# A change to a kernel

A Trainium2 kernel in raw Bass. Each change is traced through the code before it is run; then its result is given, and at the end why.

## The inputs

From the reference program:

~~~python
kernel_name = 'mk_adj_preln_d4_adj_r2_574c8e'
~~~

The reference program's inputs, by name, type and shape:

~~~text
x: float32 [4096, 128]
adj: float32 [4096, 4096]
L0_gnn_W: float32 [128, 128]
L0_gnn_a: float32 [64]
L1_gnn_W_self: float32 [128, 128]
L1_gnn_W_neigh: float32 [128, 128]
L2_gnn_W_msg: float32 [128, 128]
L2_gnn_b_msg: float32 [128]
L2_gnn_W_ih: float32 [384, 128]
L2_gnn_W_hh: float32 [384, 128]
L2_gnn_b_ih: float32 [384]
L2_gnn_b_hh: float32 [384]
L3_gnn_embed: float32 [128, 128]
L3_gnn_layer: float32 [256, 128]
L3_gnn_embed_bias: float32 [128]
L3_gnn_layer_bias: float32 [128]
~~~

## The kernel

This version passes the check below. Parts that the changes do not touch are left out, as marked.

~~~python
import concourse.bass as bass
from concourse import mybir
from contextlib import ExitStack
P = 128
N = 4096
D = 128
NT = N // P
TG = 4
NG = NT // TG
GW = TG * P
HEADS = 4
HD = D // HEADS
SPLIT = 1024.0
EPS_LN = 1e-5
EPS_BALL = 1e-7
MAX_TANH = 1.0 - 1e-6
SERIES_BELOW = 0.25
WIDE_SPREAD = 8.0
PIECE_T = NT // 2
PIECE = PIECE_T * P
NPIECE = 2 * NT
NBUF = 3
DVE_PART = PIECE // 2
ONE_FP8 = float(0x38)
PIECES_STATS, PIECES_PROJ, PIECES_SPLIT, PIECES_MAIN = 1, 1, 1, 5
PIECES_WEIGHTS = 2
FIRST_SPLIT = NG * (PIECES_STATS + PIECES_PROJ) + PIECES_WEIGHTS
FIRST_MAIN = FIRST_SPLIT + NG * PIECES_SPLIT
HI = D + HEADS + 1
LO = D + HEADS
OPW = HI + LO
CHUNKS = N // GW
TURNS_START, TURNS_ROWS, TURNS_MASK, TURNS_LOGITS, TURNS_OUT, TURNS_OPERAND = 3, 11, 3, 3, 4, 7
TURNS_HEAD = 4 + TURNS_LOGITS * CHUNKS + 5 + TURNS_OUT * CHUNKS + 1
TURNS_TILE = TURNS_MASK * CHUNKS + HEADS * TURNS_HEAD
TURN_ROWS = TURNS_START
TURN_ATTEND = TURN_ROWS + TURNS_ROWS * NT
TURN_OPERAND = TURN_ATTEND + TURNS_TILE * NT
TURN_END = TURN_OPERAND + TURNS_OPERAND * NT
MASKED = 1e9
M_SELF, M_NEIGH, M_MSG, M_HR, M_HZ, M_HN, M_EMB, M_TOP, M_BOT = range(9)
NM = 9
M_IH = NM
N_RAW = (NM + 3) * D
R_EMB, R_LAY = 0, D
R_COL = 2 * D
N_ROWS = R_COL + 8
W_TOP = 4096.0
def build_graph_stack(nc, x_rows, adj_pieces, proj, consts0, matrices, vectors, p1_rows, out_rows):
    fp32, fp16, u8, u32 = mybir.dt.float32, mybir.dt.float16, mybir.dt.uint8, mybir.dt.uint32
    fp8 = mybir.dt.float8e4
    ALU = mybir.AluOpType
    ACT = mybir.ActivationFunctionType
    AX = mybir.AxisListType
    import math
    SCALE = 1.0 / math.sqrt(HD)
    with ExitStack() as ctx:
        def sb(name, shape, dt):
            return ctx.enter_context(nc.sbuf_tensor(name, shape, dt))
        def sem(name):
            return ctx.enter_context(nc.semaphore(name))
# ... lines 62 to 65 left out
        region_st = sb("region_st", [P, NBUF * PIECE], fp32)
# ... lines 67 to 90 left out
        def take_words(n):
            at[0] += n
            return region_st[:, at[0] - n:at[0]]
# ... lines 94 to 98 left out
        def work():
            return take_words(GW)
# ... lines 101 to 115 left out
        def col4(i):
            return scr[:, 4 * i:4 * i + 4]
        def tiles(v):
            return v.rearrange("p (t d) -> p t d", d=D)
        def tile(v, t):
            return v[:, t * D:(t + 1) * D]
# ... lines 122 to 125 left out
        Z_ONLY, H_ONLY, BOTH = (0, 1), (1, 2), (0, 2)
        def pair(i, part):
            return scr[:, 4 * (i + part[0]):4 * (i + part[1])]
# ... lines 129 to 152 left out
        acc = ctx.enter_context(nc.psum_tensor("acc", [P, 8, GW], fp32))
# ... lines 154 to 156 left out
        S = {n: sem(n) for n in (
# ... lines 158 to 162 left out
            "top_ready", "topall_ready", "w16_ready", "odd_ready", "odd_sum", "flag_ready", "turn", "gen_in",
            "pre_tr", "pre_hT", "agg_full", "aThi_ready", "aT_ready", "l1_self", "l1_neigh",
            "msg_full", "msg_ready", "gates_full", "rz_ready", "t_ready", "n_ready", "u_ready", "uT_full",
            "relu_ready", "row16hi_ready", "row16_ready", "ssh_ready", "x3_ready", "h3_tr", "h3T_ready", "emb_full", "top_full", "p1_ready", "p1_out", "p1_in",
            "nrmh_ready", "nrme_ready", "nrmz_ready", "sqe_ready", "sqz_ready", "ln_in", "ln_out", "th_in", "th_out", "tha_in", "tha_out",
            "z_ready", "coef_ready", "zs_ready", "bhi_ready", "norms_full", "ssa_ready", "ssc_ready", "p2_full", "v_ready",
            "x4_ready", "out_done")}
        landing = [sem(f"landing{b}") for b in range(NBUF)]
        block = ctx.enter_context(nc.Block())
        def tile_of(g, t):
            return bass.ds(g * TG + t, 1)
        def group_of(g):
            return bass.ds(g * TG, TG)
        class Steps:
            def __init__(self, eng, s):
                self.eng, self.s, self.base, self.g, self.per, self.k = eng, s, 0, 0, 0, 0
            def loop(self, g, per):
                self.g, self.per, self.k = g, per, 0
            def end(self, trips):
                assert self.k == self.per, (self.k, self.per)
                self.base += trips * self.per
                self.g, self.per, self.k = 0, 0, 0
            def step(self, ins):
                ins.then_inc(self.s, 1)
                self.k += 1
                if not self.per:
                    self.base, self.k = self.base + 1, 0
            def settle(self):
                self.eng.wait_ge(self.s, self.base + self.g * self.per + self.k)
            def link(self, ins):
                self.step(ins)
                self.settle()
        @block.sync
        def _(sp):
# ... lines 197 to 203 left out
            def relay_and_refill(r, n_of, b):
                nxt = (b + 1) % NBUF
                sp.wait_ge(landing[nxt], 16 * r + (32 if nxt == 0 else 16))
                sp.sem_inc(S["landed"], 1)
                sp.wait_ge(S["conv_v"], n_of + 1)
                sp.wait_ge(S["conv_s"], n_of + 1)
                sp.dma_start(stage[:, b, :], adj_pieces[bass.ds(n_of + NBUF, 1)].rearrange("a p n -> p (a n)")
                             if not isinstance(n_of, int) else adj_pieces[n_of + NBUF]).then_inc(landing[b], 16)
            rounds = (NPIECE - NBUF) // NBUF
            with sp.Fori(0, rounds) as r:
# ... lines 214 to 245 left out
            def fetch_p1(g):
                buf = p1_in[:, bass.ds(g % 2 * GW, GW)] if not isinstance(g, int) else p1_in[:, g % 2 * GW:(g % 2 + 1) * GW]
                sp.dma_start(tiles(buf), p1_rows[:, group_of(g), :]).then_inc(S["p1_in"], 16)
            def store(g):
                sp.wait_ge(S["x4_ready"], g + 1)
                sp.dma_start(out_rows[:, group_of(g), :], x[:, group_of(g), :]).then_inc(S["out_done"], 16)
# ... lines 252 to 262 left out
        def _(dve):
            v = nc.vector
            me = Steps(dve, S["dve_step"])
            def copy(dst, src):
                return v.tensor_scalar(dst, src, 1.0, None, ALU.mult)
            def convert(n):
                dve.wait_ge(S["landed"], n + 1)
                adj_flat = adj[:].rearrange("p i j n -> p (i j n)")
                src = region_st[:, bass.ds((n % NBUF) * PIECE, DVE_PART)]
                v.tensor_scalar(adj_flat[:, bass.ds(n * PIECE, DVE_PART)], src, ONE_FP8, None, ALU.mult).then_inc(S["conv_v"], 1)
            def anchor():
                v.memset(small[:, 50:51], 0.0)
            def statistics(g):
                anchor()
                for t in range(TG):
                    me.step(v.bn_stats(st[:, t, :], x[:, tile_of(g, t), :].rearrange("p a d -> p (a d)")))
                me.settle()
                anchor()
                for t in range(TG):
                    me.step(v.bn_aggr(mv[:, t, :], st[:, t, :]))
                me.settle()
                me.step(copy(mean[:, group_of(g)].rearrange("p (t a) -> p t a", a=1), mv[:, :, 0:1]))
                v.tensor_scalar(rs[:, group_of(g)].rearrange("p (t a) -> p t a", a=1), mv[:, :, 1:2], EPS_LN,
                                1.0 / SPLIT ** 2, ALU.add, ALU.mult).then_inc(S["ve_ready"], 1)
            def normalised(g, dst, steps=True):
                for t in range(TG):
                    last = v.tensor_scalar(dst(t), x[:, tile_of(g, t), :].rearrange("p a d -> p (a d)"),
                                           mean[:, tile_of(g, t)],
                                           rs[:, tile_of(g, t)], ALU.subtract, ALU.mult)
                    if steps and t < TG - 1:
                        me.step(last)
                return last
# ... lines 295 to 307 left out
            with dve.Fori(0, NG) as g:
                me.loop(g, 2 * TG + 1)
                statistics(g)
                convert(g)
            me.end(NG)
            dve.wait_ge(S["rs_ready"], NG)
            def early_rows(g):
                normalised(g, lambda t: xn_early[:, bass.ds(g % 2, 1), t, :].rearrange("p a d -> p (a d)")
                           if not isinstance(g, int) else xn_early[:, g % 2, t, :], steps=False).then_inc(S["xn0_ready"], 1)
            early_rows(0)
            with dve.Fori(1, NG) as g:
# ... lines 319 to 350 left out
            def attend(g, n, prev):
                last = isinstance(g, int) and g == NG - 1
                for i in range(NPIECE - n if last else 3):
                    convert(n + i)
                    if i == 1 and prev is not None:
                        low_operand(prev, 0, xn, hs_a)
                dve.wait_ge(S["acc_full"], (g + 1) * TG)
                sums = acc[:, bass.ds(g % 2 * TG, TG), :] if not isinstance(g, int) else acc[:, g % 2 * TG:(g % 2 + 1) * TG, :]
                me.step(v.tensor_scalar(deg[:, group_of(g)].rearrange("p (t a) -> p t a", a=1), sums[:, :, D + HEADS:HI],
                                        1.0, None, ALU.mult))
# ... lines 361 to 365 left out
                v.tensor_tensor(xn.rearrange("p t (h d) -> p t h d", d=HD), num, rb, ALU.mult).then_inc(S["acc_read"], 1)
                if not last:
                    convert(n + 3)
                dve.wait_ge(S["acc_read"], g + 1)
                me.link(v.tensor_tensor(x[:, group_of(g), :], x[:, group_of(g), :], xn, ALU.add))
                statistics(g)
                if not last:
                    convert(n + 4)
                high_operand(g, 0, xn)
                if last:
                    low_operand(g, 0, xn, hs_a)
            def high_operand(g, count, xnew):
                dve.wait_ge(S["rs_ready"], g + NG + count + 1)
                normalised(g, lambda t: xnew[:, t, :]).then_inc(S["xnew_ready"], 1)
            def low_operand(g, count, xnew, hs):
                dve.wait_ge(S["hi_ready"], g + count + 1)
                dve.wait_ge(S["xnew_ready"], g + count + 1)
                v.scalar_tensor_tensor(hs[:, group_of(g), 1, :], xnew, 0.0, hs[:, group_of(g), 0, :],
                                       ALU.max, ALU.subtract).then_inc(S["hs_ready"], 1)
                dve.wait_ge(S["hs_ready"], g + count + 1)
            attend(0, FIRST_MAIN, None)
            with dve.Fori(1, NG - 1) as g:
                me.loop(g - 1, 4 + 2 * TG + 1 + TG - 1)
                attend(g, g * PIECES_MAIN + FIRST_MAIN, g - 1)
            me.end(NG - 2)
            attend(NG - 1, (NG - 1) * PIECES_MAIN + FIRST_MAIN, NG - 2)
            def general_attention():
                turn = S["turn"]
                def row_of(v3, i):
                    return v3[:, bass.ds(i, 1), :].rearrange("p a d -> p (a d)")
                def tile_statistics(i, at, scale):
                    dve.wait_ge(turn, at)
                    anchor()
                    v.bn_stats(gst, row_of(x, i)).then_inc(turn, 1)
                    dve.wait_ge(turn, at + 1)
                    anchor()
                    v.bn_aggr(gmv, gst).then_inc(turn, 1)
                    dve.wait_ge(turn, at + 2)
                    v.tensor_scalar(grs, gmv[:, 1:2], EPS_LN, scale, ALU.add, ALU.mult).then_inc(turn, 1)
                    dve.wait_ge(turn, at + 4)
                    v.tensor_scalar(gxn, row_of(x, i), gmv[:, 0:1], grs, ALU.subtract, ALU.mult).then_inc(turn, 1)
# ... lines 407 to 509 left out
            def low_aggregate(g, count):
                dve.wait_ge(S["aThi_ready"], g + count + 1)
                src = agg[:, bass.ds((g + count) % 2, 1), :].rearrange("p a n -> p (a n)")
                v.scalar_tensor_tensor(aT16[:, 1, :], src, 1.0 / SPLIT, aT16[:, 0, :], ALU.mult,
                                       ALU.subtract).then_inc(S["aT_ready"], 1)
            with dve.Fori(0, NG) as g:
# ... lines 516 to 527 left out
                low_operand(g, NG, tiles(dT), hs_b)
            me.end(NG)
            C = col4
            def artanh_start(part):
                nrm, (clipped, floored) = pair(NE_Z, part), (pair(CL, part), pair(NRM, part))
                me.step(v.tensor_scalar(floored, nrm, EPS_BALL, None, ALU.max))
                v.tensor_scalar(clipped, nrm, EPS_BALL, MAX_TANH, ALU.max, ALU.min).then_inc(S["ln_in"], 1)
            def artanh_series(part, count):
                clipped, square, series = pair(CL, part), pair(PP, part), pair(SER, part)
                dve.wait_ge(S["ln_in"], count)
                me.link(v.tensor_tensor(square, clipped, clipped, ALU.mult))
                me.step(v.reciprocal(pair(KAP, part), pair(NRM, part)))
                me.link(v.tensor_scalar(series, square, 1.0 / 11, None, ALU.mult))
                for k in (9, 7, 5, 3):
                    me.link(v.scalar_tensor_tensor(series, series, 1.0 / k, square, ALU.add, ALU.mult))
                me.step(v.scalar_tensor_tensor(series, series, 1.0, clipped, ALU.add, ALU.mult))
                me.step(v.tensor_scalar(pair(MASK, part), clipped, SERIES_BELOW, None, ALU.is_lt))
            def artanh_finish(part, count):
                series, at = pair(SER, part), pair(AT, part)
                dve.wait_ge(S["ln_out"], count)
                me.link(v.tensor_tensor(at, pair(LNP, part), pair(LNM, part), ALU.subtract))
                me.link(v.scalar_tensor_tensor(series, at, -0.5, series, ALU.mult, ALU.add))
                me.link(v.tensor_tensor(series, series, pair(MASK, part), ALU.mult))
                me.link(v.scalar_tensor_tensor(at, at, 0.5, series, ALU.mult, ALU.add))
                me.link(v.tensor_tensor(pair(KAP, part), at, pair(KAP, part), ALU.mult))
            def dots(e_tiles, bias, scale):
                for t in range(TG):
                    me.step(v.tensor_tensor_reduce(out=tile(dve_junk, t), in0=e_tiles(t), in1=bias, scale=scale,
                                                   scalar=0.0, op0=ALU.mult, op1=ALU.add, accum_out=C(DOT)[:, t:t + 1]))
            def exp_argument(kappa):
                me.link(v.tensor_tensor(C(N2), C(NE_E), kappa, ALU.mult))
                v.tensor_scalar(C(N2), C(N2), EPS_BALL, None, ALU.max).then_inc(S["th_in"], 1)
# ... lines 560 to 576 left out
            def ball_rows(e_tiles, bias):
                for t in range(TG):
                    me.step(v.tensor_scalar(tile(z_rows, t), e_tiles(t), C(CA)[:, t:t + 1], None, ALU.mult))
                me.settle()
                for t in range(TG):
                    last = v.scalar_tensor_tensor(tile(z_rows, t), bias, C(CB)[:, t:t + 1], tile(z_rows, t), ALU.mult, ALU.add)
                    if t < TG - 1:
                        me.step(last)
                last.then_inc(S["z_ready"], 1)
            def layer2(a, b, c):
                A, B, E = a is not None, b is not None, c is not None
# ... lines 588 to 594 left out
                if B:
                    dve.wait_ge(S["row16hi_ready"], b + 1)
                    v.scalar_tensor_tensor(row16[:, 1, :, :], tiles(dT), 0.0, row16[:, 0, :, :], ALU.max,
                                           ALU.subtract).then_inc(S["row16_ready"], 1)
                part = BOTH if B and E else H_ONLY if B else Z_ONLY
                count = b + 1 if B else NG + 1
                if E:
                    dve.wait_ge(S["nrmz_ready"], c + 1)
                if B:
                    dve.wait_ge(S["nrmh_ready"], b + 1)
                if B or E:
                    artanh_start(part)
                if B:
                    me.step(copy(ssh[:, group_of(b)], C(SSH)))
                if B or E:
                    artanh_series(part, count)
                if A:
# ... lines 612 to 620 left out
                    v.tensor_tensor(zT, zT, rT, ALU.add).then_inc(S["u_ready"], 1)
                if B or E:
                    artanh_finish(part, count)
                if E:
# ... lines 625 to 646 left out
            with dve.Fori(2, NG) as g:
                me.loop(g - 2, STEPS_2)
                layer2(g, g - 1, g - 2)
            me.end(NG - 2)
            layer2(None, NG - 1, NG - 2)
            layer2(None, None, NG - 1)
            def layer3(a, b):
                A, B = a is not None, b is not None
                def vrow(t):
                    return tile(dT, t)
                if A:
                    low_aggregate(a, 2 * NG)
                if B:
                    dve.wait_ge(S["nrmz_ready"], b + NG + 1)
                    artanh_start(Z_ONLY)
                    artanh_series(Z_ONLY, b + NG + 2)
                if A:
                    dve.wait_ge(S["norms_full"], a + 1)
                    copy(C(SSA), bank[5][:, 0:TG]).then_inc(S["ssa_ready"], 1)
                if B:
                    dots(vrow, b3l, 1.0)
                    artanh_finish(Z_ONLY, b + NG + 2)
                    dve.wait_ge(S["nrme_ready"], b + NG + 1)
                    exp_argument(pair(KAP, Z_ONLY))
                if A:
                    dve.wait_ge(S["nrmh_ready"], a + NG + 1)
                    v.tensor_scalar(C(N2A), C(NE_H), EPS_BALL, None, ALU.max).then_inc(S["tha_in"], 1)
                if B:
                    sum_coefficients(pair(KAP, Z_ONLY), b + NG + 1, y2l)
                if A:
                    dve.wait_ge(S["tha_in"], a + 1)
                    me.link(v.reciprocal(C(BETA), C(N2A)))
                    dve.wait_ge(S["tha_out"], a + 1)
                    me.link(v.tensor_tensor(C(BETA), C(BETA), C(THA), ALU.mult))
                    me.step(v.tensor_scalar(C(COEF), C(BETA), w_unscale[:, M_BOT:M_BOT + 1], None, ALU.mult))
                    me.link(v.tensor_tensor(C(SSC), C(BETA), C(BETA), ALU.mult))
                    me.link(v.tensor_tensor(C(SSC), C(SSC), C(SSA), ALU.mult))
                    v.tensor_tensor(C(SSC), C(SSC), ssh[:, group_of(a)], ALU.add).then_inc(S["ssc_ready"], 1)
                if B:
                    ball_rows(vrow, b3l)
                    dve.wait_ge(S["z_ready"], b + NG + 1)
                    v.tensor_tensor(x[:, group_of(b), :], x[:, group_of(b), :], tiles(z_rows), ALU.add).then_inc(S["x4_ready"], 1)
                if A:
                    dve.wait_ge(S["p1_in"], a * 16 + 16)
                    dve.wait_ge(S["p2_full"], a + 1)
                    for t in range(TG):
                        p1_t = p1_in[:, bass.ds(a % 2 * GW + t * D, D)] if not isinstance(a, int) else \
                            p1_in[:, a % 2 * GW + t * D:a % 2 * GW + (t + 1) * D]
                        last = v.scalar_tensor_tensor(vrow(t), tile(bank[3], t), C(COEF)[:, t:t + 1], p1_t, ALU.mult, ALU.add)
                        if t < TG - 1:
                            me.step(last)
                    last.then_inc(S["v_ready"], 1)
                    dve.wait_ge(S["v_ready"], a + 1)
                if B:
                    dve.wait_ge(S["x4_ready"], b + 1)
            layer3(0, None)
            with dve.Fori(1, NG) as g:
                me.loop(g - 1, STEPS_3)
                layer3(g, g - 1)
            me.end(NG - 1)
            layer3(None, NG - 1)
        @block.gpsimd
        def _(pool):
            q = nc.gpsimd
            def power(dst, src, half):
                return q.tensor_tensor(dst, src, half, ALU.pow)
            pool.wait_ge(S["consts_set"], 1)
            def inverse_deviation(g, count):
                pool.wait_ge(S["ve_ready"], g + count + 1)
                power(rs[:, group_of(g)], rs[:, group_of(g)], mhalf).then_inc(S["rs_ready"], 1)
            with pool.Fori(0, NG) as g:
                inverse_deviation(g, 0)
            pool.wait_ge(S["ext_ready"], 1)
            q.partition_all_reduce(extall, ext, P, bass.bass_isa.ReduceOp.max).then_inc(S["extall_ready"], 1)
            with pool.Fori(0, NG) as g:
                inverse_deviation(g, NG)
            pool.wait_ge(S["flag_ready"], 1)
            general = pool.value_load(flag, min_val=0, max_val=1)
            with pool.If(general > 0):
                for first, per in ((TURN_ROWS, TURNS_ROWS), (TURN_OPERAND, TURNS_OPERAND)):
                    with pool.Fori(0, NT) as i:
                        pool.wait_ge(S["turn"], i * per + (first + 3))
                        power(grs, grs, mhalf[:, 0:1]).then_inc(S["turn"], 1)
                pool.wait_ge(S["turn"], TURN_END + 1)
            pool.wait_ge(S["top_ready"], 1)
            q.partition_all_reduce(topall, top, P, bass.bass_isa.ReduceOp.max).then_inc(S["topall_ready"], 1)
            with pool.Fori(0, NG) as g:
                inverse_deviation(g, 2 * NG)
            def norm_h(g):
                pool.wait_ge(S["ssh_ready"], g + 1)
                power(col4(NE_H), col4(SSH), phalf).then_inc(S["nrmh_ready"], 1)
            def norm_e(g, count):
                pool.wait_ge(S["sqe_ready"], g + count + 1)
                power(col4(NE_E), col4(SSE), phalf).then_inc(S["nrme_ready"], 1)
            def norm_z(g):
                pool.wait_ge(S["sqz_ready"], g + 1)
                power(col4(NE_Z), col4(SSZ), phalf).then_inc(S["nrmz_ready"], 1)
            inverse_deviation(0, 3 * NG)
            with pool.Fori(1, NG) as g:
                norm_h(g - 1)
                norm_e(g - 1, 0)
                inverse_deviation(g, 3 * NG)
                norm_z(g - 1)
            norm_h(NG - 1)
            norm_e(NG - 1, 0)
            norm_z(NG - 1)
            def norms_3(g):
                pool.wait_ge(S["ssa_ready"], g + 1)
                power(col4(NE_H), col4(SSA), phalf).then_inc(S["nrmh_ready"], 1)
                pool.wait_ge(S["ssc_ready"], g + 1)
                power(col4(NE_Z), col4(SSC), phalf).then_inc(S["nrmz_ready"], 1)
            norms_3(0)
            with pool.Fori(1, NG) as g:
                norm_e(g - 1, NG)
                norms_3(g)
            norm_e(NG - 1, NG)
        @block.scalar
        def _(act):
            a = nc.scalar
            def convert(n):
                act.wait_ge(S["landed"], n + 1)
                adj_flat = adj[:].rearrange("p i j n -> p (i j n)")
                a.activation(adj_flat[:, bass.ds(n * PIECE + DVE_PART, PIECE - DVE_PART)],
                             region_st[:, bass.ds((n % NBUF) * PIECE + DVE_PART, PIECE - DVE_PART)], ACT.Copy,
                             scale=ONE_FP8).then_inc(S["conv_s"], 1)
            def relu_rows_T(g):
                act.wait_ge(S["tr0_full"], g + 1)
                dst = hT_early[:, bass.ds(g % 2, 1), :].rearrange("p a n -> p (a n)") if not isinstance(g, int) else hT_early[:, g % 2, :]
                a.activation(dst, bank[4], ACT.Relu, scale=1.0 / SPLIT).then_inc(S["hT0_ready"], 1)
            def projections(g):
                act.wait_ge(S["xp_full"], g + 1)
                for half in range(2):
                    b = bank[5 + half][:, 0:2 * (D + HEADS)].rearrange("p (t c) -> p t c", c=D + HEADS)
                    a.activation(xp[:, bass.ds(g * TG + 2 * half, 2), :], b[:, :, 0:D], ACT.Copy)
                    last = a.activation(w[:, bass.ds(g * TG + 2 * half, 2), :], b[:, :, D:D + HEADS], ACT.Copy)
                last.then_inc(S["xp_read"], 1)
            with act.Fori(0, NG) as g:
                convert(g)
            relu_rows_T(0)
            with act.Fori(1, NG) as g:
                convert(g + NG * PIECES_STATS - 1)
                relu_rows_T(g)
                projections(g - 1)
            projections(NG - 1)
            convert(NG * (PIECES_STATS + PIECES_PROJ) - 1)
            convert(FIRST_SPLIT - 2)
            act.wait_ge(S["shift_ready"], 1)
            for h in range(HEADS):
                wh = w[:, :, h:h + 1].rearrange("p t a -> p (t a)")
                a.activation(wh, wh, ACT.Exp, bias=shift[:, h:h + 1], scale=SCALE).then_inc(S["w_ready"], 1)
            act.wait_ge(S["w_ready"], HEADS)
            a.copy(op0[:, :, D:D + HEADS], w[:]).then_inc(S["whi_ready"], 1)
            convert(FIRST_SPLIT - 1)
            with act.Fori(0, NG) as g:
                act.wait_ge(S["y_ready"], g + 1)
                a.copy(op0[:, group_of(g), 0:D], xp[:, group_of(g), :]).then_inc(S["hi0_ready"], 1)
                convert(g + FIRST_SPLIT)
            def high_part(g, cnt, src, hs, func):
                act.wait_ge(S["xnew_ready"], g + cnt + 1)
                a.activation(hs[:, group_of(g), 0, :], src, func).then_inc(S["hi_ready"], 1)
            convert(FIRST_MAIN)
            with act.Fori(0, NG - 1) as g:
                for i in range(1, PIECES_MAIN):
                    convert(g * PIECES_MAIN + (FIRST_MAIN + i))
                convert(g * PIECES_MAIN + (FIRST_MAIN + PIECES_MAIN))
                high_part(g, 0, xn, hs_a, ACT.Relu)
            for n in range(FIRST_MAIN + (NG - 1) * PIECES_MAIN + 1, NPIECE):
                convert(n)
            high_part(NG - 1, 0, xn, hs_a, ACT.Relu)
            def own_rows_T(g, cnt):
                act.wait_ge(S["pre_tr"], g + cnt + 1)
                a.activation(hT16, tr16, ACT.Copy).then_inc(S["pre_hT"], 1)
            def high_aggregate(g, cnt, square):
                act.wait_ge(S["agg_full"], g + cnt + 1)
                src = agg[:, bass.ds((g + cnt) % 2, 1), :].rearrange("p a n -> p (a n)")
                if square:
                    a.activation(msgT, src, ACT.Square, scale=1.0 / SPLIT)
                a.activation(aT16[:, 0, :], src, ACT.Copy, scale=1.0 / SPLIT).then_inc(S["aThi_ready"], 1)
            def square_sums(src, sums, scale=1.0):
                for t in range(TG):
                    last = a.activation(tile(junk8, t), src(t), ACT.Square, scale=scale, accum_out=sums[:, t:t + 1])
                return last
            def logarithms(part, n):
                act.wait_ge(S["ln_in"], n)
                a.activation(pair(LNP, part), pair(CL, part), ACT.Ln, bias=1.0)
                a.activation(pair(LNM, part), pair(CL, part), ACT.Ln, bias=1.0, scale=-1.0).then_inc(S["ln_out"], 1)
            def tanh_of(n):
                act.wait_ge(S["th_in"], n)
                a.activation(col4(TH), col4(N2), ACT.Tanh).then_inc(S["th_out"], 1)
            act.wait_ge(S["flag_ready"], 1)
            general = act.value_load(flag, min_val=0, max_val=1)
            with act.If(general > 0):
                with act.Fori(0, NT) as i:
                    for h in range(HEADS):
                        k = CHUNKS * TURNS_MASK + h * TURNS_HEAD + 4 + CHUNKS * TURNS_LOGITS + 2
                        act.wait_ge(S["turn"], i * TURNS_TILE + (TURN_ATTEND + k))
                        a.activation(logits, logits, ACT.Exp, bias=gmax, accum_out=gden).then_inc(S["turn"], 1)
                act.wait_ge(S["turn"], TURN_END + 1)
            with act.Fori(0, NG) as g:
                own_rows_T(g, 0)
                high_aggregate(g, 0, False)
                high_part(g, NG, tiles(dT), hs_b, ACT.Relu)
            def layer2(s, b, c):
                A, B, E = s is not None, b is not None, c is not None
                if A:
                    if not (isinstance(s, int) and s == 0):
                        act.wait_ge(S["u_ready"], s)
                    own_rows_T(s, NG)
                    high_aggregate(s, NG, False)
                if B:
                    act.wait_ge(S["xnew_ready"], b + 2 * NG + 1)
                    a.activation(row16[:, 0, :, :], tiles(dT), ACT.Relu).then_inc(S["row16hi_ready"], 1)
                if A:
                    act.wait_ge(S["msg_full"], s + 1)
                    a.activation(msgT, bank[6], ACT.Relu, bias=b_msg, scale=w_unscale[:, M_MSG:M_MSG + 1]).then_inc(S["msg_ready"], 1)
                if E:
                    act.wait_ge(S["z_ready"], c + 1)
                    square_sums(lambda t: tile(z_rows, t), col4(SSZ)).then_inc(S["sqz_ready"], 1)
                if B:
                    act.wait_ge(S["row16_ready"], b + 1)
                    a.activation(dT, dT, ACT.Relu).then_inc(S["relu_ready"], 1)
                    act.wait_ge(S["relu_ready"], b + 1)
                    square_sums(lambda t: tile(dT, t), col4(SSH), 1.0 / SPLIT).then_inc(S["ssh_ready"], 1)
                if A:
                    act.wait_ge(S["gates_full"], s + 1)
                    a.activation(rT, bank[4], ACT.Sigmoid, bias=brz[:, 0:1], scale=w_unsplit[:, M_HR:M_HR + 1])
                    a.activation(zT, bank[5], ACT.Sigmoid, bias=brz[:, 1:2], scale=w_unsplit[:, M_HZ:M_HZ + 1]).then_inc(S["rz_ready"], 1)
                if B:
                    act.wait_ge(S["h3_tr"], b + 1)
                    a.activation(h3T16, tr16, ACT.Copy).then_inc(S["h3T_ready"], 1)
                if A:
                    act.wait_ge(S["t_ready"], s + 1)
                    a.activation(rT, rT, ACT.Tanh, bias=b_ih[:, 2:3]).then_inc(S["n_ready"], 1)
                if B or E:
                    logarithms(BOTH if B and E else H_ONLY if B else Z_ONLY, b + 1 if B else NG + 1)
                if B:
                    act.wait_ge(S["emb_full"], b + 1)
                    square_sums(lambda t: tile(bank[3], t), col4(SSE), w_unsplit[:, M_EMB:M_EMB + 1]).then_inc(S["sqe_ready"], 1)
                    act.wait_ge(S["top_full"], b + 1)
                    act.wait_ge(S["p1_out"], b * 16 + 16)
                    a.activation(p1_sb, bank[4], ACT.Copy, scale=w_unsplit[:, M_TOP:M_TOP + 1]).then_inc(S["p1_ready"], 1)
                    tanh_of(b + 1)
                if E:
                    act.wait_ge(S["coef_ready"], c + 1)
                    act.wait_ge(S["sqz_ready"], c + 1)
                    for t in range(TG):
                        r = tile(z_rows, t)
                        last = a.activation(r, r, ACT.Copy, scale=col4(COEF)[:, t:t + 1])
                    last.then_inc(S["zs_ready"], 1)
                    act.wait_ge(S["zs_ready"], c + 1)
                    a.activation(hs_a[:, group_of(c), 0, :], tiles(z_rows), ACT.Copy).then_inc(S["bhi_ready"], 1)
            act.wait_ge(S["w16_ready"], 1)
            layer2(0, None, None)
            layer2(1, 0, None)
            with act.Fori(2, NG) as g:
                layer2(g, g - 1, g - 2)
            layer2(None, NG - 1, NG - 2)
            layer2(None, None, NG - 1)
            def layer3(c, b):
                A, B = c is not None, b is not None
                if A:
                    high_aggregate(c, 2 * NG, True)
                if B:
                    act.wait_ge(S["v_ready"], b + 1)
                    square_sums(lambda t: tile(dT, t), col4(SSE)).then_inc(S["sqe_ready"], 1)
                    logarithms(Z_ONLY, b + NG + 2)
                    tanh_of(b + NG + 1)
                if A:
                    act.wait_ge(S["tha_in"], c + 1)
                    a.activation(col4(THA), col4(N2A), ACT.Tanh).then_inc(S["tha_out"], 1)
            layer3(0, None)
            with act.Fori(1, NG) as g:
                layer3(g, g - 1)
            layer3(None, NG - 1)
        @block.tensor
        def _(pe):
            mm = nc.tensor.matmul
            adj8 = adj[:].bitcast(fp8)
            def transposes(src, dst):
                for t in range(TG):
                    last = nc.tensor.transpose(dst[:, t * D:(t + 1) * D], src(t), ident[:])
                return last
            def per_tile(srcT, weights, dst):
                for t in range(TG):
                    last = mm(dst[:, t * D:(t + 1) * D], srcT[:, t * D:(t + 1) * D], weights, start=True, stop=True)
                return last
            pe.wait_ge(S["proj_in"], 16)
            mm(bank[4][:, 0:HEADS], pw[:, D:2 * D], pw[:, 2 * D:2 * D + HEADS], start=True, stop=True).then_inc(S["wa_full"], 1)
            pe.wait_ge(S["wa_done"], 1)
            pe.wait_ge(S["c0_in"], 16)
            for g in range(NG):
                pe.wait_ge(S["xn0_ready"], g + 1)
                transposes(lambda t: xn_early[:, g % 2, t, :], bank[4]).then_inc(S["tr0_full"], 1)
                pe.wait_ge(S["hT0_ready"], g + 1)
                if g:
                    pe.wait_ge(S["xp_read"], g)
                for t in range(TG):
                    half, s = t // 2, (t % 2) * (D + HEADS)
                    last = mm(bank[5 + half][:, s:s + D + HEADS], hT_early[:, g % 2, t * D:(t + 1) * D], pwa,
                              start=True, stop=True)
                last.then_inc(S["xp_full"], 1)
            pe.wait_ge(S["wlo_ready"], 1)
            def attend(it, jts):
                for jt in jts:
                    mm(bank[it % (2 * TG)][:, 0:HI], adj8[:, it, jt, :], op0[:, jt, 0:HI], start=(jt == 0), stop=False)
                    last = mm(bank[it % (2 * TG)][:, 0:LO], adj8[:, it, jt, :], op0[:, jt, HI:OPW], start=False,
                              stop=(jt == NT - 1))
                return last
            def tile_is_in(it):
                pe.wait_ge(S["conv_v"], 2 * (it + 1))
                pe.wait_ge(S["conv_s"], 2 * (it + 1))
            for g in range(NG):
                pe.wait_ge(S["op0_ready"], g + 1)
                for it in range(2 * TG):
                    if g == 0:
                        tile_is_in(it)
                    last = attend(it, range(g * TG, (g + 1) * TG))
                    if g == NG - 1:
                        last.then_inc(S["acc_full"], 1)
            for it in range(2 * TG, NT):
                tile_is_in(it)
                if it % TG == 0:
                    pe.wait_ge(S["acc_read"], it // TG - 1)
                attend(it, range(NT)).then_inc(S["acc_full"], 1)
            def split_transposes(src):
                for part in range(2):
                    for t in range(TG):
                        last = nc.tensor.transpose(tr16[:, part, t * D:(t + 1) * D], src(part, t), ident16[:])
                return last
            def rows_times(srcT, m, dst):
                for t in range(TG):
                    for part, other in ((0, 0), (0, 1), (1, 0)):
                        last = mm(tile(dst, t), srcT[:, part, t * D:(t + 1) * D], w16[:, other, m, :],
                                  start=(part + other == 0), stop=(part == 1))
                return last
            def matrix_times(m, srcT, dst, stop=True):
                for other, part in ((0, 0), (0, 1), (1, 0)):
                    last = mm(dst, w16[:, other, m, :], srcT[:, part, :], start=(part + other == 0), stop=(stop and other == 1))
                return last
            def own_transposes(s):
                c = s % NG
                if s == 0:
                    pe.wait_ge(S["w16_ready"], 1)
                hs = hs_a if s < NG else hs_b
                split_transposes(lambda part, t: hs[:, c * TG + t, part, :]).then_inc(S["pre_tr"], 1)
            def own_self(s):
                pe.wait_ge(S["pre_hT"], s + 1)
                if s:
                    pe.wait_ge(S["xnew_ready"], s + NG)
                else:
                    pe.wait_ge(S["w16_ready"], 1)
                rows_times(hT16, M_SELF, bank[4]).then_inc(S["l1_self"], 1)
            def neighbours(s):
                pe.wait_ge(S["aT_ready"], s + 1)
                rows_times(aT16, M_NEIGH, bank[3]).then_inc(S["l1_neigh"], 1)
            def hidden_gates(s):
                pe.wait_ge(S["pre_hT"], s + 1)
                if s > NG:
                    pe.wait_ge(S["rz_ready"], s - NG)
                    pe.wait_ge(S["x3_ready"], s - NG)
                    if s > NG + 1:
                        pe.wait_ge(S["p1_ready"], s - NG - 1)
                else:
                    pe.wait_ge(S["hs_ready"], 2 * NG)
                matrix_times(M_HR, hT16, bank[4], stop=False)
                matrix_times(M_HZ, hT16, bank[5], stop=False)
                matrix_times(M_HN, hT16, bank[7])
            def message(s):
                pe.wait_ge(S["aT_ready"], s + 1)
                if s > NG:
                    pe.wait_ge(S["t_ready"], s - NG)
                matrix_times(M_MSG, aT16, bank[6]).then_inc(S["msg_full"], 1)
            def message_gates(s):
                pe.wait_ge(S["msg_ready"], s - NG + 1)
                mm(bank[4], tile(w_ih, 0), msgT, start=False, stop=True)
                mm(bank[5], tile(w_ih, 1), msgT, start=False, stop=True)
                mm(bank[6], tile(w_ih, 2), msgT, start=True, stop=True).then_inc(S["gates_full"], 1)
            def update_back(s):
                pe.wait_ge(S["u_ready"], s - NG + 1)
                for t in range(TG):
                    last = nc.tensor.transpose(tile(bank[7], t), tile(zT, t), ident[:])
                last.then_inc(S["uT_full"], 1)
            def new_transposes(s):
                pe.wait_ge(S["row16_ready"], s - NG + 1)
                split_transposes(lambda part, t: row16[:, part, t, :]).then_inc(S["h3_tr"], 1)
            def embed(s):
                pe.wait_ge(S["h3T_ready"], s - NG + 1)
                if s > NG:
                    pe.wait_ge(S["z_ready"], s - NG)
                rows_times(h3T16, M_EMB, bank[3]).then_inc(S["emb_full"], 1)
            def own_part(s):
                if s > NG:
                    pe.wait_ge(S["p1_ready"], s - NG)
                if s + 1 < 2 * NG:
                    pe.wait_ge(S["rz_ready"], s - NG + 2)
                rows_times(h3T16, M_TOP, bank[4]).then_inc(S["top_full"], 1)
            def norms(s):
                pe.wait_ge(S["aT_ready"], s + 1)
                for t in range(TG):
                    last = mm(bank[5][:, t:t + 1], tile(msgT, t), ones_col, start=True, stop=True)
                last.then_inc(S["norms_full"], 1)
            def bottom(s):
                pe.wait_ge(S["aT_ready"], s + 1)
                if s == 2 * NG:
                    pe.wait_ge(S["z_ready"], NG)
                rows_times(aT16, M_BOT, bank[3]).then_inc(S["p2_full"], 1)
            own = {1: {44: own_transposes, 56: own_self}, 2: {62: own_transposes}, 3: {}}
            after = {1: {8: neighbours},
                     2: {1: hidden_gates, 6: message, 11: message_gates},
                     3: {11: norms, 13: bottom}}
            late = {15: new_transposes, 26: embed, 32: own_part}
            back = {44: update_back}
            final = {36: update_back, 45: new_transposes, 46: embed, 47: own_part}
            pe.wait_ge(S["acc_read"], NG)
            pe.wait_ge(S["odd_ready"], 1)
            mm(bank[0][0:1, 0:1], odd, ones_col, start=True, stop=True).then_inc(S["odd_sum"], 1)
            pe.wait_ge(S["flag_ready"], 1)
            general = pe.value_load(flag, min_val=0, max_val=1)
            with pe.If(general > 0):
                turn = S["turn"]
                pe.wait_ge(turn, 1)
                mm(bank[0][:, 0:2 * HEADS], gw[:, D:2 * D], gw[:, 2 * D:2 * D + 2 * HEADS], start=True, stop=True).then_inc(turn, 1)
                with pe.Fori(0, NT) as i:
                    at = i * TURNS_ROWS + TURN_ROWS
                    pe.wait_ge(turn, at + 6)
                    nc.tensor.transpose(bank[0][:, 0:D], gxn, ident[:]).then_inc(turn, 1)
                    pe.wait_ge(turn, at + 9)
                    mm(bank[1][:, 0:D], tile(pT, 0), gw[:, 0:D], start=True, stop=True).then_inc(turn, 1)
                with pe.Fori(0, NT) as i:
                    at = i * TURNS_TILE + TURN_ATTEND
                    for c in range(CHUNKS):
                        pe.wait_ge(turn, at + (c * TURNS_MASK + 1))
                        for t in range(TG):
                            last = mm(tile(bank[0], t), a16[:, t * P:(t + 1) * P], ident16[:], start=True, stop=True)
                        last.then_inc(turn, 1)
                    for h in range(HEADS):
                        k = CHUNKS * TURNS_MASK + h * TURNS_HEAD
                        pe.wait_ge(turn, at + (k + 2))
                        mm(bank[1][:, 0:1], tile(pT, 0), wa[:, HEADS + h:HEADS + h + 1],
                           start=True, stop=True).then_inc(turn, 1)
                        for c in range(CHUNKS):
                            pe.wait_ge(turn, at + (k + 4 + c * TURNS_LOGITS))
                            mm(bank[2], wa_wide, hT_all[:, c * GW:(c + 1) * GW], start=True, stop=True).then_inc(turn, 1)
                        k += 4 + CHUNKS * TURNS_LOGITS + 5
                        for c in range(CHUNKS):
                            pe.wait_ge(turn, at + (k + c * TURNS_OUT))
                            transposes(lambda t: logits[:, (c * TG + t) * P:(c * TG + t + 1) * P], bank[3]).then_inc(turn, 1)
                            pe.wait_ge(turn, at + (k + c * TURNS_OUT + 2))
                            for t in range(TG):
                                last = mm(bank[4][:, 0:HD], tile(pT, t), xp[:, c * TG + t, h * HD:(h + 1) * HD],
                                          start=(t == 0), stop=(t == TG - 1))
                            last.then_inc(turn, 1)
                pe.wait_ge(turn, TURN_END + 1)
            for s in range(3 * NG):
                layer, c = s // NG + 1, s % NG
                hs = hs_b if layer == 2 else hs_a
                if s >= 2:
                    pe.wait_ge(S["aT_ready"], s - 1)
                dst = agg[:, s % 2, :].rearrange("p (a b) -> p a b", a=TG)
                for k in range(2 * NT):
                    jt, part = k // 2, k % 2
                    if k and s and k in after[(s - 1) // NG + 1]:
                        after[(s - 1) // NG + 1][k](s - 1)
                    if k in late and NG <= s - 2 < 2 * NG - 1:
                        late[k](s - 2)
                    if k in back and NG <= s - 1 < 2 * NG - 1:
                        back[k](s - 1)
                    if k in final and s == 2 * NG:
                        final[k](s - 1)
                    if k in own[layer]:
                        own[layer][k](s)
                    if c == 0 and jt % TG == 0 and part == 0:
                        pe.wait_ge(S["hs_ready"], (layer - 1) * NG + jt // TG + 1)
                    last = mm(dst, hs[:, jt, part, :], adj8[:, c * TG:(c + 1) * TG, jt, :],
                              start=(k == 0), stop=(k == 2 * NT - 1))
                last.then_inc(S["agg_full"], 1)
            for k in after[3]:
                after[3][k](3 * NG - 1)
def kernel(**inputs):
    import numpy as _np
    import concourse.bacc as _bacc
    from concourse import mybir as _mybir
    from concourse.bass_utils import run_bass_kernel_spmd as _run
    g = {k: _np.asarray(v) for k, v in inputs.items()}
    f = _np.float32
    rows = lambda b: _np.broadcast_to(b[None, :], (P, D))
    blocks = _np.zeros((D, 2 * HEADS), f)
    for h in range(HEADS):
        blocks[h * HD:(h + 1) * HD, h] = g["L0_gnn_a"][:HD]
        blocks[h * HD:(h + 1) * HD, HEADS + h] = g["L0_gnn_a"][HD:]
    arrays = {
        "x_rows": g["x"].reshape(NT, P, D).transpose(1, 0, 2),
        "adj_pieces": g["adj"].reshape(NT, P, 2, PIECE_T, P).transpose(0, 2, 4, 3, 1).reshape(NPIECE, P, PIECE),
        "proj": _np.concatenate([g["L0_gnn_W"], g["L0_gnn_W"].T, blocks], axis=1),
        "consts0": _np.eye(P, dtype=f),
        "matrices": _np.concatenate([
            g["L1_gnn_W_self"], g["L1_gnn_W_neigh"], g["L2_gnn_W_msg"].T, g["L2_gnn_W_hh"].T, g["L3_gnn_embed"],
            g["L3_gnn_layer"][:D], g["L3_gnn_layer"][D:], g["L2_gnn_W_ih"].T], axis=1),
        "vectors": _np.concatenate([
            rows(g["L3_gnn_embed_bias"]), rows(g["L3_gnn_layer_bias"]), g["L2_gnn_b_msg"][:, None],
            g["L2_gnn_b_ih"].reshape(3, D).T, g["L2_gnn_b_hh"].reshape(3, D).T, _np.zeros((P, 1), f)], axis=1),
    }
    arrays = {k: _np.ascontiguousarray(a) for k, a in arrays.items()}
    nc = _bacc.Bacc("TRN2", target_bir_lowering=False, num_devices=1)
    args = [nc.dram_tensor(k, a.shape, _mybir.dt.from_np(a.dtype), kind="ExternalInput").ap() for k, a in arrays.items()]
    p1 = nc.dram_tensor("p1_rows", (P, NT, D), _mybir.dt.float32, kind="Internal").ap()
    out = nc.dram_tensor("out_rows", (P, NT, D), _mybir.dt.float32, kind="ExternalOutput").ap()
    build_graph_stack(nc, *args, p1, out)
    r = _run(nc, [arrays], core_ids=[0])
    return r.results[0]["out_rows"].transpose(1, 0, 2).reshape(N, D)
~~~

## The check

Each version is built for the chip and then run in the instruction-level simulator with its race detector on. The run must end, and the outputs must be finite and agree with the reference within bounds. A version can fail by a data race, a semaphore race, a deadlock, NaN or inf, wrong values, a read of memory that it has not written, or a refusal by the build. The simulator fills memory that was never written with NaN and refuses most reads of bytes that still belong to an earlier tile.

## Change 1, to the kernel above

~~~diff
--- before.py
+++ after.py
@@ -1056,7 +1056,9 @@
                      3: {11: norms, 13: bottom}}
             late = {15: new_transposes, 26: embed, 32: own_part}
             back = {44: update_back}
-            final = {36: update_back, 45: new_transposes, 46: embed, 47: own_part}
+            FIRST, SECOND, THIRD = 2 * NG, 2 * NG + 1, 2 * NG + 2
+            after_first = {11: norms, 13: bottom}
+            after_second = {50: norms, 52: bottom}
             pe.wait_ge(S["acc_read"], NG)
             pe.wait_ge(S["odd_ready"], 1)
             mm(bank[0][0:1, 0:1], odd, ones_col, start=True, stop=True).then_inc(S["odd_sum"], 1)
@@ -1097,31 +1099,48 @@
                                           start=(t == 0), stop=(t == TG - 1))
                             last.then_inc(turn, 1)
                 pe.wait_ge(turn, TURN_END + 1)
-            for s in range(3 * NG):
+            def aggregate(s, first, end):
                 layer, c = s // NG + 1, s % NG
                 hs = hs_b if layer == 2 else hs_a
-                if s >= 2:
+                if s >= 2 and first == 0:
                     pe.wait_ge(S["aT_ready"], s - 1)
                 dst = agg[:, s % 2, :].rearrange("p (a b) -> p a b", a=TG)
-                for k in range(2 * NT):
+                for k in range(first, end):
                     jt, part = k // 2, k % 2
-                    if k and s and k in after[(s - 1) // NG + 1]:
+                    if s == THIRD and k in after_first:
+                        after_first[k](FIRST)
+                    if s == THIRD and k in after_second:
+                        after_second[k](SECOND)
+                    if k and s and s not in (SECOND, THIRD) and k in after[(s - 1) // NG + 1]:
                         after[(s - 1) // NG + 1][k](s - 1)
                     if k in late and NG <= s - 2 < 2 * NG - 1:
                         late[k](s - 2)
                     if k in back and NG <= s - 1 < 2 * NG - 1:
                         back[k](s - 1)
-                    if k in final and s == 2 * NG:
-                        final[k](s - 1)
                     if k in own[layer]:
                         own[layer][k](s)
-                    if c == 0 and jt % TG == 0 and part == 0:
+                    if (c == 0 or s == SECOND) and jt % TG == 0 and part == 0:
                         pe.wait_ge(S["hs_ready"], (layer - 1) * NG + jt // TG + 1)
                     last = mm(dst, hs[:, jt, part, :], adj8[:, c * TG:(c + 1) * TG, jt, :],
                               start=(k == 0), stop=(k == 2 * NT - 1))
-                last.then_inc(S["agg_full"], 1)
-            for k in after[3]:
-                after[3][k](3 * NG - 1)
+                if end == 2 * NT:
+                    last.then_inc(S["agg_full"], 1)
+            for s in range(2 * NG):
+                aggregate(s, 0, 2 * NT)
+            aggregate(FIRST, 0, 36)
+            update_back(FIRST - 1)
+            aggregate(SECOND, 0, 40)
+            aggregate(FIRST, 36, 40)
+            new_transposes(FIRST - 1)
+            embed(FIRST - 1)
+            own_part(FIRST - 1)
+            for k in (40, 48, 56):
+                aggregate(FIRST, k, k + 8)
+                aggregate(SECOND, k, k + 8)
+            for s in range(THIRD, 3 * NG):
+                aggregate(s, 0, 2 * NT)
+            norms(3 * NG - 1)
+            bottom(3 * NG - 1)
 def kernel(**inputs):
     import numpy as _np
     import concourse.bacc as _bacc
~~~

### Trace

1. The diff, hunk by hunk.
 - The `final` table goes. `FIRST, SECOND, THIRD` become 16, 17, 18, with tables `after_first` (norms at 11, bottom at 13) and `after_second` (norms at 50, bottom at 52).
 - The loop body becomes `aggregate(s, first, end)`. The `aT_ready` wait is taken only at `first == 0`, and `agg_full` is incremented only at `end == 2 * NT`, that is 64.
 - Inside it, SECOND and THIRD skip the ordinary `after` table. THIRD runs norms and bottom for both 16 and 17, and SECOND gains the `hs_ready` waits.
 - The schedule becomes: steps 0..15 whole; FIRST 0..35; `update_back(15)`; SECOND 0..39; FIRST 36..39; `new_transposes`, `embed`, `own_part` of 15; FIRST and SECOND in alternating blocks of 8; then steps 18..23 whole; then norms and bottom of 23.
 - Touched, among others: `agg`, banks 3, 4, 5 and 7, `tr16`, `msgT`, `aT16`, `hs_a`, and semaphores `agg_full`, `aT_ready`, `hs_ready`, `norms_full`, `p2_full`.

2. Coverage of k. FIRST runs 0..35, 36..39, 40..47, 48..55, 56..63. SECOND runs 0..39, 40..47, 48..55, 56..63. Each k appears once, start falls at k=0 and stop at k=63. `agg_full` reaches 17 after FIRST's last block and 18 after SECOND's. Both increments come from the PE, in order. Counts are sound.

3. Do two open accumulations damage each other? FIRST writes `agg[:, 0, :]` and SECOND `agg[:, 1, :]`. Each holds 4*128 = 512 fp32 columns, 2 KiB. The declaration of `agg` is left out, but a single matmul fills one 512-column slice, and the Trainium skill's PSUM page limits a matmul to one bank, so each slice is a whole bank. That page also says a first matmul clears bits only in its own bank. The groups do not disturb each other.

4. Is `agg` free when overwritten? FIRST waits `aT_ready >= 15`, covering reads of step 14 in slot 0. SECOND waits `aT_ready >= 16`, covering step 15 in slot 1; `message(15)` already took that wait at FIRST's k=6. THIRD waits 17 before slot 0 is reused. Closed.

5. Are the `hs_a` rows ready? FIRST waits at jt 0, 4, ..., 16 for 17..21 within k<36. SECOND 0..39 reaches jt 19, which needs 21. Blocks 40, 48 and 56 wait 22, 23 and 24 at jt 20, 24, 28. Every read is covered.

6. Can those waits lock up? `new_transposes(15)` needs `row16_ready` 8, which depends on the gates at k=11 and on `update_back(15)`, both issued earlier. `embed(15)` needs `z_ready` 7, from group 6, whose embed and top part were issued at FIRST's k=26 and 32. `own_part(15)` needs `p1_ready` 7, likewise. Group 7's finish (`hs_ready` 24) then has its inputs before the block at 56. Parts of layer2 are left out; the printed lines show no cycle.

7. Moved consumers: `norms(16)` and `bottom(16)` formerly ran at k=11 and 13 of step 17, before step 17's `agg_full` increment. They now run in step 18, after it. Question: what keeps step 17's evacuation from overwriting `msgT` and `aT16` before they are read? ScalarE's `high_aggregate(c, 2 * NG, True)` begins `act.wait_ge(S["agg_full"], g + cnt + 1)`. For c=1 that is 18, now met before `norms(16)` is even issued.

8. `msgT` first. ScalarE's queue reaches c=1 only after `layer3(0, None)`, which ends with `act.wait_ge(S["tha_in"], c + 1)`, value 1. VectorE increments `tha_in` after `nrmh_ready` 9. Pool raises that after `ssa_ready` 1, and VectorE raises that after `norms_full` 1. The last matmul of `norms(16)` carries `norms_full`, and the TensorE page says matmuls complete in program order. So `msgT` is read before step 17's Square writes it. That half closes.

9. `aT16` next. `bottom(16)` runs `rows_times(aT16, M_BOT, bank[3])`, twelve matmuls reading both halves, and increments `p2_full` on the last. Does ScalarE wait on it before `a.activation(aT16[:, 0, :], src, ACT.Copy, ...)` of c=1?
 - ScalarE's waits from there back are `agg_full` 18, `tha_in` 1 and `agg_full` 17.
 - `agg_full` 17 and 18 precede `bottom(16)` in PE order.
 - `tha_in` 1 follows `norms_full` 1 only. `norms` sits at k=11, followed by the k=11 and k=12 aggregation matmuls, then `bottom` at k=13.
 - VectorE waits `p2_full` 1 only later in `layer3(0, None)`, after its `tha_in` increment, just before writing `vrow`.
 - In `layer3(1, 0)` ScalarE does `high_aggregate` first; the `v_ready` wait, which would carry `p2_full`, comes after.
 So no semaphore path joins the reads in `bottom(16)` to this write.

10. Could another new wait stand in for it? `low_aggregate(1, 16)` writes `aT16[:, 1, :]` on VectorE after `p2_full` 1, so the low half is ordered. The high half on ScalarE is not. The old order came wholly from `agg_full` 18 following `bottom(16)` on the PE. In likely timing the chain through VectorE, Pool, VectorE and ScalarE may outlast the twelve matmuls, but duration orders nothing. The engines are independent and synchronise only through semaphores, as the architecture page of the Trainium skill states.

11. The remaining moves. `norms(17)` at k=50 and `bottom(17)` at k=52 wait `aT_ready` 18, which VectorE raises after reading banks 5 and 3 for group 0, so those writes are ordered. `agg_full` 19 follows `bottom(17)`, so c=2 overwrites safely. From step 19 on, `after[3]` restores the usual order: 18 in step 19, up to 22 in step 23, with 23 at the end. `bottom(16)` still takes its `z_ready` 8 wait. These close.

12. Weighing. Accumulation banks, row readiness, counts and liveness hold. One fault remains: ScalarE's step-17 write of `aT16[:, 0, :]` is not ordered after TensorE's reads in `bottom(16)`, on any schedule. Values may well come out right, but a race detector should report the unordered SBUF pair. A data race is forecast.

Verdict before the run: it fails with a data race (chance of passing: 12 in 100).

### Result

The version failed with a data race.

~~~text
RaceCondition: Single-core race (core 0)
WRITE(region_st) without proper synchronization with prior op READ(region_st) which is PE instruction #4013, but this WRITE is only synchronized with PE instructions through #4009.
Prior Instruction I-8563 :  PE Matmult out=[dt.float32@acc_set+1536:[[4096, 128], [1, 128]]] in=[dt.float16@region_st_set+3472:[[12288, 128], [1, 128]], dt.float16@region_st_set+4080:[[12288, 128], [1, 128]]] start_tensor_calc=False stop_tensor_calc=False tile_size=(128, 128) tile_position=(0, 0) 
Current Instruction I-3546 : ACT Activation out=[dt.float16@region_st_set+4080:[[12288, 128], [1, 512]]] in=[dt.float32@acc_set:R[Activation_tmp_3543][[4096, 128], [1, 512]], 0, 0.0009765625, 0] func=ActivationFunctionType.Copy  update:S[aThi_ready]++1
~~~

## Trying a fix

Step 9 found this fault. PE #4013 writes `acc_set+1536`, bank 3, and reads `region_st_set+4080`: a `bottom(16)` matmul. ScalarE's I-3546 overwrites that `aT16` half, synchronised only through #4009. A repair must make ScalarE wait on `p2_full` before group c's aggregate; waiting there keeps the new PE schedule.

~~~diff
--- before.py
+++ after.py
@@ -906,4 +906,6 @@
                 A, B = c is not None, b is not None
                 if A:
+                    if not (isinstance(c, int) and c == 0):
+                        act.wait_ge(S["p2_full"], c)
                     high_aggregate(c, 2 * NG, True)
                 if B:
~~~

`p2_full` reaches 1 on the last matmul of `bottom(16)`, so the write for c=1 follows every read. For c=2 the wait is met by `bottom(17)` at k=52, before `agg_full` 19; later groups follow likewise. No cycle appears: `bottom(16)` needs `aT_ready` 17 and `z_ready` 8, neither of which needs ScalarE's c=1 work. PE alone raises `p2_full`, in order. The main risk is a second hazard in left-out lines that this one hid. Chance of passing: 90 in 100.

The patched version passed the check.

The pass bears out the missing wait in the simulator; the patched version was not run on a chip. The patch cures the fault and keeps the interleaved schedule. It gives up the overlap of group 1's Square into `msgT` with `bottom(16)`. The cause says a repair "must make ScalarE wait on `p2_full`"; not so: issuing `bottom(16)` before `norms(16)` would let `tha_in` 1 carry the order. For c=2 and later the wait adds no order, since `agg_full` already follows.

## Why change 1 failed

The deciding rule comes from the Trainium skill's architecture page: engines synchronise only through semaphores, so an increment proves only the work ordered before it. Before the change, `bottom(16)` stood at k=13 of step 17, so `agg_full` 18 came after it and protected the high half.

A chip has the same hazard; an early write could corrupt the product that `bottom(16)` puts in `bank[3]`. Whether timing there reaches it is not run.

The trace in hindsight. The race forecast before the run was right. Steps 9 and 10 decided it and hold: one lists ScalarE's waits, the other separates the low half, ordered on VectorE, from the high half. Step 6 leaned partly on left-out layer2 lines.

The patched version keeps the interleaved schedule and the k values of the change, and it passes, which supports steps 2 to 6 and 11 in the simulator. Step 10's guess that the chain may outlast the twelve matmuls remains not run on a chip.

To carry over. When a consumer on any engine is moved past a semaphore increment, list every writer that used that increment as proof that the consumer's reads were over. Check each buffer and each half separately, since a later semaphore may cover one engine's write and not another's.
